# Masked activations kept in the scratch buffer `w_sb`, with the exact-threshold fallback moved after the fast masking

A Trainium2 kernel in raw Bass, reviewed for correctness before it was run.

## The reference

~~~python
import numpy as np
import jax
import jax.numpy as jnp
def _softmax(x, axis=-1):
    return jax.nn.softmax(x, axis=axis)
def _gelu(x):
    return jax.nn.gelu(x, approximate=True)
def _silu(x):
    return jax.nn.silu(x)
def _sigmoid(x):
    return jax.nn.sigmoid(x)
def _layernorm(x, axis=-1, eps=1e-05):
    m = jnp.mean(x, axis=axis, keepdims=True)
    v = jnp.var(x, axis=axis, keepdims=True)
    return (x - m) / jnp.sqrt(v + eps)
def _scatter_add(tgt, idx, src, axis=0):
    return tgt.at[idx].add(src)
def _segment_sum(src, seg, n):
    return jax.ops.segment_sum(src, seg, n)
kernel_name = 'mk_seq_postln_d1_jaxref_r4_28171b'
def setup_inputs(seed: int=0):
    np.random.seed(seed)
    _w = jnp.asarray
    def _L0_attn_setup():
        import jax, jax.numpy as jnp
        import numpy as np
        ETA = 0.01
        ALPHA = 0.95
        THRESHOLD = 1.0
        B, S, IN, OUT = (4, 512, 512, 512)
        def _reference_tuple_inner(x, W, target_W, delta_W):
            y = jnp.einsum('bsi,oi->bso', x, W + delta_W)
            predicted = jnp.einsum('bsi,oi->bso', x, target_W)
            teach = y - predicted
            surprise = jnp.mean(jnp.linalg.norm(teach, axis=-1))
            denom = jnp.float32(B * S)
            delta = jnp.einsum('bso,bsi->oi', teach, x) / denom
            new_delta_W = jnp.where(surprise > THRESHOLD, ALPHA * delta_W + ETA * delta, delta_W)
            return (y, new_delta_W)
        key = jax.random.key(seed)
        k1, k2, k3, k4 = jax.random.split(key, 4)
        bound = 1.0 / np.sqrt(IN)
        x = jax.random.normal(k1, (B, S, IN), dtype=jnp.float32)
        W = jax.random.uniform(k2, (OUT, IN), jnp.float32, -bound, bound)
        target_W = jax.random.uniform(k3, (OUT, IN), jnp.float32, -bound, bound)
        delta_W = 0.01 * jax.random.normal(k4, (OUT, IN), dtype=jnp.float32)
        return {'x': x, 'W': W, 'target_W': target_W, 'delta_W': delta_W}
    _L0_attn_in = _L0_attn_setup()
    def _L0_ffn_setup():
        import jax, jax.numpy as jnp
        import numpy as np
        TARGET_SPARSITY = 0.9
        LN_EPS = 1e-05
        def ternary_quant(W):
            scale = jnp.mean(jnp.abs(W))
            q = jnp.clip(jnp.round(W / (scale + 1e-08)), -1.0, 1.0) * scale
            return W + jax.lax.stop_gradient(q - W)
        def layernorm(x, gamma, beta):
            mu = jnp.mean(x, axis=-1, keepdims=True)
            var = jnp.var(x, axis=-1, keepdims=True)
            return (x - mu) * jax.lax.rsqrt(var + LN_EPS) * gamma + beta
        key = jax.random.key(seed)
        ks = jax.random.split(key, 3)
        B, S, D, N = (4, 512, 512, 2048)
        x = jax.random.normal(ks[0], (B, S, D), dtype=jnp.float32)
        W_syn = jax.random.normal(ks[1], (N, D), dtype=jnp.float32) * (1.0 / np.sqrt(D))
        b_syn = jnp.zeros((N,), dtype=jnp.float32)
        W_out = jax.random.normal(ks[2], (D, N), dtype=jnp.float32) * (1.0 / np.sqrt(N))
        b_out = jnp.zeros((D,), dtype=jnp.float32)
        gamma = jnp.ones((D,), dtype=jnp.float32)
        beta = jnp.zeros((D,), dtype=jnp.float32)
        return {'x': x, 'W_syn': W_syn, 'b_syn': b_syn, 'W_out': W_out, 'b_out': b_out, 'gamma': gamma, 'beta': beta}
    _L0_ffn_in = _L0_ffn_setup()
    _d = {'L0_attn_x': _L0_attn_in['x'], 'L0_attn_W': _L0_attn_in['W'], 'L0_attn_target_W': _L0_attn_in['target_W'], 'L0_attn_delta_W': _L0_attn_in['delta_W'], 'L0_ffn_W_syn': _L0_ffn_in['W_syn'], 'L0_ffn_b_syn': _L0_ffn_in['b_syn'], 'L0_ffn_W_out': _L0_ffn_in['W_out'], 'L0_ffn_b_out': _L0_ffn_in['b_out'], 'L0_ffn_gamma': _L0_ffn_in['gamma'], 'L0_ffn_beta': _L0_ffn_in['beta']}
    _x0 = _d['L0_attn_x']
    _d['L0_attn_x'] = jax.random.normal(jax.random.fold_in(jax.random.key(seed), 1), (8, 512, 512), dtype=_x0.dtype)
    del _x0
    return _d
def reference(L0_attn_x, L0_attn_W, L0_attn_target_W, L0_attn_delta_W, L0_ffn_W_syn, L0_ffn_b_syn, L0_ffn_W_out, L0_ffn_b_out, L0_ffn_gamma, L0_ffn_beta):
    def _L0_attn_ref(x, W, target_W, delta_W):
        import jax, jax.numpy as jnp
        import numpy as np
        ETA = 0.01
        ALPHA = 0.95
        THRESHOLD = 1.0
        B, S, IN, OUT = (4, 512, 512, 512)
        def _reference_tuple_inner(x, W, target_W, delta_W):
            y = jnp.einsum('bsi,oi->bso', x, W + delta_W)
            predicted = jnp.einsum('bsi,oi->bso', x, target_W)
            teach = y - predicted
            surprise = jnp.mean(jnp.linalg.norm(teach, axis=-1))
            denom = jnp.float32(B * S)
            delta = jnp.einsum('bso,bsi->oi', teach, x) / denom
            new_delta_W = jnp.where(surprise > THRESHOLD, ALPHA * delta_W + ETA * delta, delta_W)
            return (y, new_delta_W)
        return _reference_tuple_inner(x, W, target_W, delta_W)[0]
    def _L0_ffn_ref(x, W_syn, b_syn, W_out, b_out, gamma, beta):
        import jax, jax.numpy as jnp
        import numpy as np
        TARGET_SPARSITY = 0.9
        LN_EPS = 1e-05
        def ternary_quant(W):
            scale = jnp.mean(jnp.abs(W))
            q = jnp.clip(jnp.round(W / (scale + 1e-08)), -1.0, 1.0) * scale
            return W + jax.lax.stop_gradient(q - W)
        def layernorm(x, gamma, beta):
            mu = jnp.mean(x, axis=-1, keepdims=True)
            var = jnp.var(x, axis=-1, keepdims=True)
            return (x - mu) * jax.lax.rsqrt(var + LN_EPS) * gamma + beta
        B, S, D = x.shape
        N = W_syn.shape[0]
        x_flat = x.reshape(-1, D)
        z = x_flat @ ternary_quant(W_syn).T + b_syn
        k = max(1, int(N * (1.0 - TARGET_SPARSITY)))
        topv, _ = jax.lax.top_k(z, k)
        thresh = topv[:, -1:]
        hidden = jnp.where(z >= thresh, jax.nn.relu(z), 0.0)
        out = hidden @ ternary_quant(W_out).T + b_out
        out = out.reshape(B, S, D)
        return layernorm(x + out, gamma, beta)
    x = L0_attn_x
    x = _layernorm(x + _L0_attn_ref(x, L0_attn_W, L0_attn_target_W, L0_attn_delta_W), axis=-1)
    x = _layernorm(x + _L0_ffn_ref(x, L0_ffn_W_syn, L0_ffn_b_syn, L0_ffn_W_out, L0_ffn_b_out, L0_ffn_gamma, L0_ffn_beta), axis=-1)
    return x
_drawn_inputs = setup_inputs
def setup_inputs(seed=0):
    import zlib
    import numpy as np
    out = dict(_drawn_inputs(seed))
    spreads = {'L0_ffn_b_syn': (0.0, 0.1),
     'L0_ffn_b_out': (0.0, 0.1),
     'L0_ffn_gamma': (1.0, 0.2),
     'L0_ffn_beta': (0.0, 0.1)}
    factors = {}
    for name, (base, spread) in spreads.items():
        noise = np.random.default_rng([zlib.crc32(name.encode()), seed]).standard_normal(out[name].shape)
        drawn = base * np.exp(spread * noise) if base else spread * noise
        out[name] = jnp.asarray(drawn.astype(out[name].dtype))
    for name, factor in factors.items():
        out[name] = (out[name] * factor).astype(out[name].dtype)
    return out
~~~

## The kernel before

This version passed the check below.

Parts that the change does not touch are left out, as marked.

~~~python
import concourse.bass as bass
from concourse import mybir
from contextlib import ExitStack
FP32 = mybir.dt.float32
FP16 = mybir.dt.float16
I32 = mybir.dt.int32
ALU = mybir.AluOpType
ACT = mybir.ActivationFunctionType
AX = mybir.AxisListType.X
P = 128
TOK, D, N = 4096, 512, 2048
TILES = TOK // P
PAIRS = TILES // 2
KD = D // P
KN = N // P
QB = 4
HALF = N // 2
NZ = 256
BANK = 512
TOPK = max(1, int(N * (1.0 - 0.9)))
LN_EPS = 1e-5
H_LIMIT = 16384.0
X_SCALE = 512.0
U_SCALE = X_SCALE * X_SCALE
VAR_EPS = LN_EPS * X_SCALE * X_SCALE
ROUNDS = 5
SPREAD = 1.2945
MIDDLE = TOPK - 4.5
SIGN_MID = 2 * MIDDLE - N
SLOPE = 0.9 / (2 * N * 0.1755)
DAMP = 0.4
GATE = 8.5
LOWEST = -3.0e38
EARLY, BETWEEN = 30, 8
L_SEL, L_MM3, L_LN2, L_OUT = 2, 3, 4, 4
A_X, A_LN1, A_MM1 = 1, 3, 3
LAST = TILES - 1 + L_OUT
ZS, XS, OS = 6, 8, 3
TAIL = 4
# ... lines 40 to 43 left out
def postln_kernel(nc, x, xT, wT, dwT, w_synT, b_syn, w_outT, b_out, gamma, beta, out):
    ctx = ExitStack()
    with ctx:
        def sb(name, shape, dt=FP32):
            return ctx.enter_context(nc.sbuf_tensor(name, shape, dt))
        def pb(name, shape, dt=FP32):
            return ctx.enter_context(nc.psum_tensor(name, shape, dt))
        def sem(name):
            return ctx.enter_context(nc.semaphore(name))
# ... lines 53 to 69 left out
        xhT = sb("xhT", [P, 2, 2 * KD, P], FP16)
        z_sb = sb("z_sb", [P, ZS, N])
        w_sb = sb("w_sb", [P, N])
        hh = sb("hh", [P, 2, 2, N], FP16)
        hT = sb("hT", [P, 2, 2, KN, P], FP16)
        junk = sb("junk", [P, 2, N], FP16)
# ... lines 76 to 91 left out
        pick = sb("pick", [P, 2, 8])
        thr = sb("thr", [P, 2])
        hit = sb("hit", [P, 2])
        ok = sb("ok", [P, 2])
# ... lines 96 to 111 left out
        side = [hT[:, j, 1 - j, 8 * k:8 * (k + 1), :].rearrange("p k t -> p (k t)") for j in range(2) for k in range(2)]
        syn_in = [z_sb[:, k, :] for k in range(KD)]
        out_in = [hh[:, k, :, :].rearrange("p h n -> p (h n)").bitcast(FP32) for k in range(2)] + \
                 [z_sb[:, KD + k, :] for k in range(2)]
        dw_in = w_sb[:, :].rearrange("p (k n) -> p k n", k=KD)
        ident = y_sb[:, 0, 0:P]
        x_loaded = [sem(f"x_loaded{j}") for j in range(2)]
# ... lines 119 to 124 left out
        stored = [sem(f"stored{j}") for j in range(2)]
        pool_setup = sem("pool_setup")
        consts_made = sem("consts_made")
        weff_made = sem("weff_made")
        vecs_made = sem("vecs_made")
        abs_summed = sem("abs_summed")
        nnz_summed = sem("nnz_summed")
        part_summed = sem("part_summed")
        sums_ready = sem("sums_ready")
        scaled = sem("scaled")
        over = sem("over")
        t_syn_made = sem("t_syn_made")
        t_out_made = sem("t_out_made")
        setup_step = sem("setup_step")
        b_norm2 = sem("b_norm2")
        b_norm = sem("b_norm")
        sigma_var = sem("sigma_var")
        sigma_step = sem("sigma_step")
        u_ready = sem("u_ready")
        sq_done = [sem(f"sq_done{k}") for k in range(3)]
        r_mean = sem("r_mean")
        v_mean = sem("v_mean")
        ln_var = sem("ln_var")
        rs_ready = sem("rs_ready")
        b3_ready = sem("b3_ready")
        x1_ready = sem("x1_ready")
        x_hi = sem("x_hi")
        x_lo = sem("x_lo")
        xT_done = [sem(f"xT_done{j}") for j in range(2)]
        z_ready = sem("z_ready")
        z_evac = sem("z_evac")
        counted = sem("counted")
        t_first = sem("t_first")
        base_made = sem("base_made")
        t_second = sem("t_second")
        update_step = sem("update_step")
        updated = [sem(f"updated{r}") for r in (2, 3)]
        masked = sem("masked")
        max8_done = sem("max8_done")
        thr_made = sem("thr_made")
        selected = sem("selected")
        flag_ready = sem("flag_ready")
        flag_read = sem("flag_read")
        h_made = sem("h_made")
        h_hi = sem("h_hi")
        h_lo = sem("h_lo")
        hiT = [[sem(f"hiT{j}{i}") for i in range(j + 1)] for j in range(2)]
        loT = [[sem(f"loT{j}{i}") for i in range(j + 1)] for j in range(2)]
        x1b_made = sem("x1b_made")
        x1g_made = sem("x1g_made")
        m3_done = sem("m3_done")
        r_made = sem("r_made")
        centred = sem("centred")
        v_made = sem("v_made")
        y_ready = sem("y_ready")
        def ln_no(s):
            return s + A_LN1 + 1
        def count_no(t, r):
            s = t + (r == ROUNDS - 1)
            whole = 4 * upto(s - 1) + upto(s - 2)
            order = [0] * live(s) + [4] * live(s - 1) + [1, 2, 3] * live(s)
            if s == 1:
                order = [0, 1, 4, 2, 3]
            return whole + order.index(r) + 1
        def parts(t):
            return [slice(0, HALF), slice(HALF, N)] if t == TILES - 1 else [slice(0, N)]
        def chunks(cut):
            return slice(cut.start // P, cut.stop // P)
        def flag_at(t):
            if t < OS:
                return o_ps[t][0:1, 0:1]
            return z_ps[0:1, 1, 0:1]
        block = ctx.enter_context(nc.Block())
        @block.sync
        def _(sp):
            xT_v = xT.rearrange("(k p) t -> p k t", p=P)
            out_v = out.rearrange("(t p) d -> p t d", p=P)
            syn_v = w_synT.rearrange("(k p) n -> p k n", p=P)
            outw_v = w_outT.rearrange("(k p) d -> p k d", p=P)
            def load(pair):
                j = pair % 2
                wait(sp, u_ready, 2 * pair - 2)
                sp.dma_start(xT_sb[:, j, :, :], xT_v[:, :, pair * 2 * P:(pair + 1) * 2 * P]).then_inc(x_loaded[j], 16)
            def load_out(k):
                dst = out_in[k].rearrange("p (c d) -> p c d", d=D)
                sp.dma_start(dst, outw_v[:, QB * k:QB * (k + 1), :]).then_inc(out_loaded[k], 16)
            wT_v, dwT_v = (a.rearrange("(k p) n -> p k n", p=P) for a in (wT, dwT))
            for h in range(2):
                sp.dma_start(weff[:, 2 * h:2 * h + 2, :], wT_v[:, 2 * h:2 * h + 2, :]).then_inc(weff_loaded[h], 16)
                sp.dma_start(dw_in[:, 2 * h:2 * h + 2, :], dwT_v[:, 2 * h:2 * h + 2, :]).then_inc(weff_loaded[h], 16)
            load(0)
            sp.dma_start(b_in[:, :], b_syn.rearrange("(p a) -> p a", p=P)).then_inc(b_loaded, 16)
            for k in range(KD):
                sp.dma_start(syn_in[k], syn_v[:, k, :]).then_inc(syn_loaded[k], 16)
            def transpose_x(t):
                j = t % 2
                sp.wait_ge(x_hi, t + 1)
                sp.wait_ge(x_lo, t + 1)
                wait(sp, z_ready, 2 * t - 2)
                sp.dma_start_transpose(out=xhT[:, j, :, :], in_=xh[:, j, :, :].rearrange("p h d -> p (h d)"))\
                    .then_inc(xT_done[j], 16)
            def transpose_hi(t):
                j = t % 2
                for i, cut in enumerate(parts(t)):
                    sp.wait_ge(h_hi, t + 1 + i)
                    wait(sp, m3_done, t - 1)
                    sp.dma_start_transpose(out=hT[:, j, 0, chunks(cut), :], in_=hh[:, j, 0, cut]).then_inc(hiT[j][i], 16)
            def transpose_lo(t):
                j = t % 2
                for i, cut in enumerate(parts(t)):
                    sp.wait_ge(h_lo, t + 1 + i)
                    wait(sp, m3_done, t - 1)
                    sp.dma_start_transpose(out=hT[:, j, 1, chunks(cut), :], in_=hh[:, j, 1, cut]).then_inc(loT[j][i], 16)
            def store(t):
                j = t % 2
                sp.wait_ge(y_ready, t + 1)
                sp.dma_start(out_v[:, t:t + 1, :], y_sb[:, j:j + 1, :]).then_inc(stored[j], 16)
            transpose_x(0)
            sp.dma_start(bias_z[:, :], b_syn.rearrange("(a n) -> a n", a=1).broadcast_to([P, N]))\
                .then_inc(bsyn_loaded, 16)
            load(1)
            load_out(0)
            load_out(1)
            load_out(2)
            transpose_x(1)
            load_out(3)
            for k, src in enumerate((b_out, gamma, beta)):
                sp.dma_start(vecs[:, k, :], src.rearrange("(a n) -> a n", a=1).broadcast_to([P, D])).then_inc(vec_loaded, 16)
            load(2)
            for s in range(1, LAST + 2):
                if s % 2 and (s + 5) // 2 < PAIRS:
                    load((s + 5) // 2)
                if live(s + A_X):
                    transpose_x(s + A_X)
                if live(s - L_SEL):
                    transpose_hi(s - L_SEL)
                    transpose_lo(s - L_SEL)
                if live(s - 1 - L_OUT):
                    store(s - 1 - L_OUT)
            for j in range(2):
                sp.wait_ge(stored[j], 16 * (TILES // 2))
        @block.gpsimd
        def _(pool):
            g = nc.gpsimd
            made = 0
            for ap, value in ((ident, 0.0), (ones[:, :], 1.0), (cst[:, 0:3], -0.5), (cst[:, 3:4], 0.5),
                              (sums[:, :, :], 0.0), (ss[:, :, :], 0.0), (nmean[:, :, :], 0.0)):
                g.memset(ap, value).then_inc(pool_setup, 1)
# ... lines 273 to 283 left out
            def sigma():
# ... lines 285 to 287 left out
                g.tensor_scalar(start[:, 1:2], start[:, 0:1], SPREAD, sc[:, 17:18], ALU.mult, ALU.add).then_inc(sigma_step, 1)
                g.tensor_scalar(start[:, 2:3], start[:, 0:1], -SLOPE, None, ALU.mult).then_inc(sigma_step, 1)
                pool.wait_ge(sigma_step, 3)
                g.tensor_scalar(start[:, 3:4], start[:, 2:3], SIGN_MID, start[:, 1:2], ALU.mult, ALU.add).then_inc(sigma_step, 1)
                g.tensor_scalar(start[:, 4:5], start[:, 2:3], SIGN_MID, None, ALU.mult).then_inc(sigma_step, 1)
                pool.wait_ge(sigma_step, 5)
            def mean_r(t):
                pool.wait_ge(r_made, t + 1)
                wait(pool, sq_done[1], t - 1)
                g.tensor_scalar(nmean[:, 0, t % 2:t % 2 + 1], sums[:, 0, t % 2:t % 2 + 1], -1.0 / D, None, ALU.mult)\
                    .then_inc(r_mean, 1)
            def mean_v(t):
                pool.wait_ge(v_made, t + 1)
                wait(pool, sq_done[2], t - 1)
                g.tensor_scalar(nmean[:, 1, t % 2:t % 2 + 1], sums[:, 1, t % 2:t % 2 + 1], -1.0 / D, None, ALU.mult)\
                    .then_inc(v_mean, 1)
            def scales(s):
# ... lines 305 to 330 left out
            def update(t, r):
# ... lines 332 to 335 left out
                if r == 2:
                    pool.wait_ge(counted, count_no(t, 1))
                    made_old = step(g.tensor_scalar(old, signs[:, j, r - 1:r], SIGN_MID, None, ALU.add))
                    pool.wait_ge(update_step, made_old)
                pool.wait_ge(counted, count_no(t, r))
                crossed = step(g.tensor_scalar(q[0], signed, SIGN_MID, old, ALU.add, ALU.mult))
                made_dev = step(g.tensor_scalar(new, signed, SIGN_MID, None, ALU.add))
                pool.wait_ge(update_step, crossed)
                damp = step(g.tensor_scalar(q[1], q[0], 0.0, -DAMP, ALU.is_lt, ALU.mult))
                move = new
                if r == ROUNDS - 2:
                    pool.wait_ge(update_step, made_dev)
                    squared = step(g.tensor_scalar(q[2], new, new, None, ALU.mult))
                pool.wait_ge(update_step, damp)
                damped = step(g.tensor_scalar(slope[:, j, r:r + 1], q[1], before, before, ALU.mult, ALU.add))
# ... lines 351 to 390 left out
        def _(act):
            a_ = nc.scalar
            def sum_syn(k, i, n):
                act.wait_ge(syn_loaded[k], 16)
                wait(act, abs_summed, i - 1)
                a_.activation(junk[:, i % 2, 0:n], syn_in[k][:, 0:n], ACT.Abs, accum_out=psyn[:, k:k + 1]).then_inc(abs_summed, 1)
            def sign_syn(i):
                c, k = divmod(i, KD)
                act.wait_ge(scaled, 1)
                wait(act, t_syn_made, i - 3)
                a_.activation(side[i % 4], syn_in[k][:, c * HALF:(c + 1) * HALF], ACT.Sign, bias=sc[:, 2:3])\
                    .then_inc(over, 1)
            def sum_out(k):
                act.wait_ge(out_loaded[k], 16)
                act.wait_ge(nnz_summed, 1)
                act.wait_ge(abs_summed, 2 + k)
                a_.activation(junk[:, k % 2, :], out_in[k], ACT.Abs, accum_out=pout[:, k:k + 1]).then_inc(abs_summed, 1)
            def sum_nnz():
                act.wait_ge(t_syn_made, KD)
                act.wait_ge(abs_summed, 2)
                a_.activation(junk[:, 0, 0:KD * NZ].rearrange("p (k n) -> p k n", k=KD), t_syn[:, :, 0:NZ], ACT.Square,
                              accum_out=nsyn[:, :]).then_inc(nnz_summed, 1)
            def square1(s, t):
                act.wait_ge(u_ready, t + 1)
                wait(act, ln_var, ln_no(s - 2))
                wait(act, sq_done[0], t)
                a_.activation(junk_ln[:, 0, :], u_ps[:, :], ACT.Square, scale=1.0 / X_SCALE,
                              accum_out=ss[:, s % 2, 0:1]).then_inc(sq_done[0], 1)
            def square2(s, t):
                act.wait_ge(r_mean, t + 1)
                wait(act, ln_var, ln_no(s - 2))
                wait(act, sq_done[1], t)
                a_.activation(junk_ln[:, 1, :], o_ps[t % OS][:, :], ACT.Square, bias=nmean[:, 0, t % 2:t % 2 + 1],
                              accum_out=ss[:, s % 2, 1:2]).then_inc(sq_done[1], 1)
            def square3(s, t):
                act.wait_ge(v_mean, t + 1)
                wait(act, ln_var, ln_no(s - 2))
                wait(act, sq_done[2], t)
                a_.activation(junk_ln[:, 2, :], o_ps[t % OS][:, :], ACT.Square, bias=nmean[:, 1, t % 2:t % 2 + 1],
                              accum_out=ss[:, s % 2, 2:3]).then_inc(sq_done[2], 1)
            def count(t, r):
# ... lines 432 to 435 left out
                    act.wait_ge(nnz_summed, 1)
                    act.wait_ge(abs_summed, 4)
                    at = start[:, 1:2]
                else:
                    at = t_col[:, j, r:r + 1]
                    if r == 1:
                        act.wait_ge(t_first, t + 1)
                    elif r == 2:
                        act.wait_ge(t_second, t + 1)
                    else:
                        act.wait_ge(updated[r - 3], t + 1)
                    if r == ROUNDS - 1:
                        wait(act, selected, t - 1)
                n = count_no(t, r)
                wait(act, counted, n - 2)
                a_.activation(junk[:, n % 2, :], z_sb[:, t % ZS, :], ACT.Sign, bias=at, scale=-1.0,
                              accum_out=signs[:, j, r:r + 1]).then_inc(counted, 1)
            def first_step(t):
                act.wait_ge(counted, count_no(t, 0))
                a_.activation(t_col[:, t % 2, 1:2], signs[:, t % 2, 0:1], ACT.Identity,
                              bias=start[:, 3:4], scale=start[:, 2:3]).then_inc(t_first, 1)
            def second_step(t):
                act.wait_ge(counted, count_no(t, 1))
                act.wait_ge(base_made, t + 1)
                a_.activation(t_col[:, t % 2, 2:3], signs[:, t % 2, 1:2], ACT.Identity,
                              bias=base[:, t % 2:t % 2 + 1], scale=start[:, 2:3]).then_inc(t_second, 1)
            def ln1_out(s, t):
                act.wait_ge(rs_ready, ln_no(s))
                wait(act, x1g_made, t - XS + 1)
                a_.activation(x1s[:, t % XS, :], u_ps[:, :], ACT.Copy, scale=rs[:, s % 2, 0:1]).then_inc(x1_ready, 1)
            def hi_x(t):
                act.wait_ge(x1_ready, t + 1)
                wait(act, xT_done[t % 2], 16 * (t // 2))
                a_.activation(xh[:, t % 2, 0, :], x1s[:, t % XS, :], ACT.Copy).then_inc(x_hi, 1)
            def ln3_out(s, t):
                act.wait_ge(b3_ready, t + 1)
                wait(act, stored[t % 2], 16 * (t // 2))
                a_.activation(y_sb[:, t % 2, :], o_ps[t % OS][:, :], ACT.Identity, bias=b3[:, s % 2:s % 2 + 1],
                              scale=rs[:, s % 2, 2:3]).then_inc(y_ready, 1)
            def hi_h(t):
                wait(act, h_lo, t - 1)
                wait(act, hiT[t % 2][0], 16 * (t // 2))
                for i, cut in enumerate(parts(t)):
                    act.wait_ge(h_made, t + 1 + i)
                    a_.activation(hh[:, t % 2, 0, cut], z_sb[:, t % ZS, cut], ACT.Copy, scale=sc[:, 6:7]).then_inc(h_hi, 1)
            square1(-3, 0)
            ln1_out(-3, 0)
            hi_x(0)
            sum_syn(2, 0, N)
            sum_syn(3, 1, HALF)
            square1(-2, 1)
            sign_syn(0)
            sign_syn(1)
            sign_syn(2)
            ln1_out(-2, 1)
            hi_x(1)
            sign_syn(3)
            sign_syn(4)
            sum_nnz()
            for i in range(5, 8):
                sign_syn(i)
            sum_out(0)
            square1(-1, 2)
            sum_out(1)
            count(0, 0)
            first_step(0)
            ln1_out(-1, 2)
            hi_x(2)
            count(0, 1)
            second_step(0)
            square1(0, 3)
            count(0, 2)
            ln1_out(0, 3)
            count(0, 3)
            hi_x(3)
            for s in range(1, LAST + 1):
                l, e, a = s - L_MM3, s - L_OUT, s + A_LN1
                if live(s):
                    count(s, 0)
                if live(s):
                    first_step(s)
                if live(a):
                    square1(s, a)
                if s == TILES:
                    count(s - 1, 4)
                if live(l):
                    square2(s, l)
                if live(s - 1) and 1 < s < TILES:
                    count(s - 1, 4)
# ... lines 525 to 544 left out
        def _(dve):
# ... lines 546 to 575 left out
            def sum_syn(k, n0, i):
                dve.wait_ge(syn_loaded[k], 16)
                src = syn_in[k][:, n0:N]
                link(v.scalar_tensor_tensor(w_sb[:, n0:N], src, -1.0, src, ALU.mult, ALU.max, accum_out=psyn[:, i:i + 1]))
            def first_sums():
                dve.wait_ge(b_loaded, 16)
# ... lines 582 to 585 left out
            def syn_scale():
                dve.wait_ge(abs_summed, 2)
                v.tensor_reduce(part[:, 0:1], psyn[:, :], AX, ALU.add).then_inc(part_summed, 1)
                dve.wait_ge(sums_ready, 1)
                link(v.tensor_scalar(sc[:, 0:1], o_ps[0][:, 0:1], 1.0 / (N * D), None, ALU.mult))
                link(v.tensor_scalar(sc[:, 1:2], sc[:, 0:1], 1e-8, 0.5, ALU.add, ALU.mult))
                v.tensor_scalar(sc[:, 2:3], sc[:, 1:2], -1.0, None, ALU.mult).then_inc(scaled, 1)
                dve.wait_ge(scaled, 1)
                v.tensor_copy(sc[:, 16:17], o_ps[0][:, 2:3]).then_inc(b_norm2, 1)
                link(v.tensor_scalar(sc[:, 17:18], o_ps[0][:, 1:2], 1.0 / N, None, ALU.mult))
            def scaling():
                dve.wait_ge(b_norm, 1)
                link(v.scalar_tensor_tensor(sc[:, 4:5], sc[:, 0:1], float(D), sc[:, 3:4], ALU.mult, ALU.add))
                link(v.tensor_scalar(sc[:, 4:5], sc[:, 4:5], 1e-20, None, ALU.max))
                link(v.tensor_scalar(sc[:, 5:6].bitcast(I32), sc[:, 4:5].bitcast(I32), 0x7F800000, None,
                                     ALU.bitwise_and))
                link(v.reciprocal(sc[:, 6:7], sc[:, 5:6]))
                link(v.tensor_scalar(sc[:, 6:7], sc[:, 6:7], H_LIMIT, None, ALU.mult))
            def spread():
                v.tensor_scalar(sc[:, 7:8], sc[:, 0:1], 1.0 / X_SCALE, None, ALU.mult).then_inc(setup_step, 1)
                v.tensor_scalar(sc[:, 12:13], sc[:, 16:17], 1.0 / N, None, ALU.mult).then_inc(setup_step, 1)
                v.tensor_scalar(sc[:, 13:14], sc[:, 17:18], sc[:, 17:18], None, ALU.mult).then_inc(setup_step, 1)
                v.tensor_scalar(sc[:, 15:16], sc[:, 0:1], sc[:, 0:1], 1.0 / NZ, ALU.mult, ALU.mult).then_inc(setup_step, 1)
                nstep[0] += 4
                dve.wait_ge(setup_step, nstep[0])
                link(v.tensor_tensor(sc[:, 12:13], sc[:, 12:13], sc[:, 13:14], ALU.subtract))
                link(v.tensor_scalar(sc[:, 12:13], sc[:, 12:13], 0.0, None, ALU.max))
            def spread_out():
                dve.wait_ge(sums_ready, 2)
                v.scalar_tensor_tensor(sc[:, 14:15], o_ps[1][:, 0:1], sc[:, 15:16], sc[:, 12:13], ALU.mult, ALU.add)\
                    .then_inc(sigma_var, 1)
            def sum_out(k):
                dve.wait_ge(out_loaded[k], 16)
                link(v.scalar_tensor_tensor(w_sb[:, :], out_in[k], -1.0, out_in[k], ALU.mult, ALU.max,
                                            accum_out=pout[:, k:k + 1]))
            def out_part():
                dve.wait_ge(abs_summed, 4)
                v.tensor_reduce(part_out[:, :], pout[:, :], AX, ALU.add).then_inc(part_summed, 1)
            def out_scale():
                dve.wait_ge(sums_ready, 3)
                link(v.tensor_scalar(sc[:, 8:9], o_ps[2][:, 0:1], 1.0 / (N * D), None, ALU.mult))
                link(v.tensor_scalar(sc[:, 9:10], sc[:, 8:9], 1e-8, 0.5, ALU.add, ALU.mult))
                link(v.tensor_scalar(sc[:, 10:11], sc[:, 9:10], -1.0, None, ALU.mult))
                link(v.tensor_scalar(sc[:, 11:12], sc[:, 5:6], sc[:, 8:9], X_SCALE / H_LIMIT, ALU.mult, ALU.mult))
            def out_weights(k):
                wait(dve, t_out_made, k)
                link(v.tensor_scalar(neg_out, out_in[k], sc[:, 10:11], None, ALU.is_lt))
                v.scalar_tensor_tensor(t_out[:, QB * k:QB * (k + 1), :].rearrange("p c d -> p (c d)"), out_in[k],
                                       sc[:, 9:10], neg_out, ALU.is_gt, ALU.subtract).then_inc(t_out_made, 1)
            def scale_vecs():
                dve.wait_ge(vec_loaded, 48)
                v.tensor_scalar(vecs[:, :, :], vecs[:, :, :], X_SCALE, None, ALU.mult).then_inc(vecs_made, 1)
            def lo_h(t):
                j = t % 2
                wait(dve, loT[j][0], 16 * (t // 2))
                for i, cut in enumerate(parts(t)):
                    dve.wait_ge(h_hi, t + 1 + i)
                    v.scalar_tensor_tensor(hh[:, j, 1, cut], z_sb[:, t % ZS, cut], sc[:, 6:7], hh[:, j, 0, cut], ALU.mult,
                                           ALU.subtract).then_inc(h_lo, 1)
            def below(t):
                dve.wait_ge(updated[-1], t + 1)
                wait(dve, max8_done, t)
                z = z_sb[:, t % ZS, :]
                v.scalar_tensor_tensor(w_sb[:, :], z, t_col[:, t % 2, ROUNDS - 1:ROUNDS], z, ALU.is_le, ALU.mult)\
                    .then_inc(masked, 1)
            def top8(t):
                dve.wait_ge(masked, t + 1)
                v.max(out=m8[:, t % 2, :], in_=w_sb[:, :]).then_inc(max8_done, 1)
            def select(t):
                j = t % 2
                said = signs[:, j, ROUNDS - 1:ROUNDS]
                dve.wait_ge(max8_done, t + 1)
                dve.wait_ge(counted, count_no(t, 4))
                v.tensor_scalar(pick[:, j, :], place[:, :], said, None, ALU.is_equal, ALU.add,
                                accum_out=hit[:, j:j + 1]).then_inc(thr_made, 1)
                dve.wait_ge(thr_made, 2 * t + 1)
                v.scalar_tensor_tensor(ok[:, j:j + 1], m8[:, j, 0:1], t_col[:, j, ROUNDS - 1:ROUNDS], hit[:, j:j + 1],
                                       ALU.is_lt, ALU.mult).then_inc(selected, 1)
                v.scalar_tensor_tensor(pick[:, j, :], place[:, :], said, m8[:, j, :],
                                       ALU.is_equal, ALU.mult, accum_out=thr[:, j:j + 1]).then_inc(thr_made, 1)
            def evac(t, c):
                dve.wait_ge(z_ready, 2 * t + c + 1)
                if t == 0:
                    dve.wait_ge(bsyn_loaded, 16)
                if c == 0:
                    wait(dve, h_lo, t - ZS + 1)
                if t == KD:
                    dve.wait_ge(t_out_made, KD)
                v.scalar_tensor_tensor(z_sb[:, t % ZS, c * HALF:(c + 1) * HALF], z_ps[:, c, :], sc[:, 7:8],
                                       bias_z[:, c * HALF:(c + 1) * HALF], ALU.mult, ALU.add).then_inc(z_evac, 1)
            def lo_x(t):
                j = t % 2
                dve.wait_ge(x_hi, t + 1)
                wait(dve, xT_done[j], 16 * (t // 2))
                v.tensor_tensor(xh[:, j, 1, :], x1s[:, t % XS, :], xh[:, j, 0, :], ALU.subtract).then_inc(x_lo, 1)
            def general(t):
                j = t % 2
                dve.wait_ge(flag_ready, t + 1)
                v.tensor_copy(flag[:, :], flag_at(t)).then_inc(flag_read, 1)
                dve.wait_ge(flag_read, t + 1)
                good = dve.value_load(flag[0:1, 0:1], min_val=0, max_val=P)
                with dve.If(good != P):
                    v.tensor_copy(w_sb[:, :], z_sb[:, t % ZS, :])
                    dve.drain()
                    full, last = divmod(TOPK - 1, 8)
                    with dve.Fori(0, full):
                        v.max(out=m8[:, j, :], in_=w_sb[:, :])
                        dve.drain()
                        v.match_replace(out=w_sb[:, :], in_to_replace=m8[:, j, :], in_values=w_sb[:, :],
                                        imm_value=LOWEST)
                        dve.drain()
                    v.max(out=m8[:, j, :], in_=w_sb[:, :])
                    dve.drain()
                    v.tensor_scalar(thr[:, j:j + 1], m8[:, j, last:last + 1], 0.0, None, ALU.max)
                    dve.drain()
            def hidden(t):
                dve.wait_ge(thr_made, 2 * t + 2)
                for cut in parts(t):
                    z = z_sb[:, t % ZS, cut]
                    v.scalar_tensor_tensor(z, z, thr[:, t % 2:t % 2 + 1], z, ALU.is_ge, ALU.mult).then_inc(h_made, 1)
            def centre(s, t):
                dve.wait_ge(rs_ready, ln_no(s - 1))
                if t == 0:
                    dve.wait_ge(vecs_made, 1)
                v.scalar_tensor_tensor(o_ps[t % OS][:, :], o_ps[t % OS][:, :], nmean[:, 0, t % 2:t % 2 + 1], gamma_s,
                                       ALU.add, ALU.mult).then_inc(centred, 1)
            def add_v(s, t):
                dve.wait_ge(centred, t + 1)
                dve.wait_ge(x1g_made, t + 1)
                wait(dve, v_mean, t - 1)
                v.scalar_tensor_tensor(o_ps[t % OS][:, :], o_ps[t % OS][:, :], rs[:, (s - 1) % 2, 1:2], x1g[:, t % 2, :],
                                       ALU.mult, ALU.add, accum_out=sums[:, 1, t % 2:t % 2 + 1]).then_inc(v_made, 1)
            def add_r(t):
                dve.wait_ge(m3_done, t + 1)
                dve.wait_ge(x1b_made, t + 1)
                wait(dve, r_mean, t - 1)
                v.scalar_tensor_tensor(o_ps[t % OS][:, :], o_ps[t % OS][:, :], sc[:, 11:12], x1b[:, t % 2, :],
                                       ALU.mult, ALU.add, accum_out=sums[:, 0, t % 2:t % 2 + 1]).then_inc(r_made, 1)
            first_weights(0)
            first_weights(1)
            first_sums()
            sum_syn(0, 0, 0)
            lo_x(0)
            sum_syn(1, 0, 1)
            sum_syn(3, HALF, KD)
            syn_scale()
            for i in range(3):
                syn_weights(i)
            spread()
            syn_weights(3)
            lo_x(1)
            for i in range(4, 7):
                syn_weights(i)
            spread_out()
            evac(0, 0)
            syn_weights(7)
            evac(0, 1)
            scaling()
            sum_out(2)
            evac(1, 0)
            sum_out(3)
            out_part()
            lo_x(2)
            evac(1, 1)
            out_scale()
            out_weights(0)
            below(0)
            top8(0)
            out_weights(1)
            select(0)
            lo_x(3)
            evac(2, 0)
            general(0)
            hidden(0)
            scale_vecs()
            evac(2, 1)
            out_weights(2)
            lo_h(0)
            out_weights(3)
            for s in range(3, LAST + 1):
                f, l, d, a = s - L_SEL, s - L_MM3, s - L_LN2, s + A_X
                if s == 3:
                    evac(s, 0)
                if live(f):
                    below(f)
                    top8(f)
                if live(a):
                    lo_x(a)
                if live(f):
                    select(f)
                if live(d):
                    centre(s, d)
                if live(f):
                    general(f)
                    hidden(f)
                if live(d):
                    add_v(s, d)
                if live(s) and s > 3:
                    evac(s, 0)
                if live(f):
                    lo_h(f)
                if live(s):
                    evac(s, 1)
                if live(l):
                    add_r(l)
        @block.tensor
        def _(pe):
            mm = nc.tensor.matmul
            def mm1(t):
                j = (t // 2) % 2
                pe.wait_ge(x_loaded[j], 16 * (t // 4 + 1))
                wait(pe, x1_ready, t)
                for k in range(KD):
                    if t == 0:
                        pe.wait_ge(weff_made, k + 1)
                    last = mm(u_ps[:, :], xT_sb[:, j, k, (t % 2) * P:(t % 2 + 1) * P], weff[:, k, :],
                              start=k == 0, stop=k == KD - 1)
                last.then_inc(u_ready, 1)
            def mm2(t, c):
                j = t % 2
                if c == 0:
                    pe.wait_ge(xT_done[j], 16 * (t // 2 + 1))
                if c == 1 and OS <= t - L_SEL:
                    pe.wait_ge(flag_read, t - L_SEL + 1)
                wait(pe, z_evac, 2 * t + c - 1)
                for k in range(KD):
                    if t == 0:
                        pe.wait_ge(t_syn_made, c * KD + k + 1)
                    for h in range(2):
                        for b in range(HALF // BANK):
                            n0 = c * HALF + b * BANK
                            last = mm(z_ps[:, c, b * BANK:(b + 1) * BANK], xhT[:, j, h * KD + k, :],
                                      t_syn[:, k, n0:n0 + BANK], start=k == 0 and h == 0,
                                      stop=k == KD - 1 and h == 1)
                last.then_inc(z_ready, 1)
            def mm3_hi(t):
                j = t % 2
                wait(pe, y_ready, t - OS + 1)
                if t < OS:
                    pe.wait_ge(flag_read, t + 1)
                for i, cut in enumerate(parts(t)):
                    pe.wait_ge(hiT[j][i], 16 if i else 16 * (t // 2 + 1))
                    for c in range(cut.start // P, cut.stop // P):
                        mm(o_ps[t % OS][:, :], hT[:, j, 0, c, :], t_out[:, c, :], start=c == 0, stop=False)
            def mm3_lo(t):
                j = t % 2
                for i, cut in enumerate(parts(t)):
                    pe.wait_ge(loT[j][i], 16 if i else 16 * (t // 2 + 1))
                    for c in range(cut.start // P, cut.stop // P):
                        last = mm(o_ps[t % OS][:, :], hT[:, j, 1, c, :], t_out[:, c, :], start=False, stop=c == KN - 1)
                last.then_inc(m3_done, 1)
# ... lines 837 to 883 left out
_INS = ["x", "xT", "wT", "dwT", "w_synT", "b_syn", "w_outT", "b_out", "gamma", "beta"]
def kernel(L0_attn_x, L0_attn_W, L0_attn_target_W, L0_attn_delta_W, L0_ffn_W_syn, L0_ffn_b_syn, L0_ffn_W_out,
# ... lines 886 to 898 left out
    for name in _INS:
        a = np.ascontiguousarray(host[name])
        arrays[f"in_{name}"] = a
        args.append(nc.dram_tensor(f"in_{name}", a.shape, mybir.dt.from_np(a.dtype), kind="ExternalInput").ap())
    args.append(nc.dram_tensor("out_y", (TOK, D), FP32, kind="ExternalOutput").ap())
# ... lines 904 to 907 left out
~~~

## The change

The fast threshold is now applied as soon as `select` has produced it. `hidden` writes the masked activations into `w_sb` and leaves `z_sb` untouched, so the scalar engine can start its fp16 high half without waiting for the flag round trip. `general` then checks the flag. If any row missed, it recomputes the threshold, the masked tile and the high half, and a new semaphore `h_checked` releases the high-half transpose. Because `hi_h` and `lo_h` no longer read `z_sb`, `evac` may reuse its slot after `h_made` instead of `h_lo`.

~~~diff
--- before.py
+++ after.py
@@ -165,8 +165,9 @@
         selected = sem("selected")
         flag_ready = sem("flag_ready")
         flag_read = sem("flag_read")
         h_made = sem("h_made")
+        h_checked = sem("h_checked")
         h_hi = sem("h_hi")
         h_lo = sem("h_lo")
         hiT = [[sem(f"hiT{j}{i}") for i in range(j + 1)] for j in range(2)]
         loT = [[sem(f"loT{j}{i}") for i in range(j + 1)] for j in range(2)]
@@ -224,8 +225,9 @@
                 sp.dma_start_transpose(out=xhT[:, j, :, :], in_=xh[:, j, :, :].rearrange("p h d -> p (h d)"))\
                     .then_inc(xT_done[j], 16)
             def transpose_hi(t):
                 j = t % 2
+                sp.wait_ge(h_checked, t + 1)
                 for i, cut in enumerate(parts(t)):
                     sp.wait_ge(h_hi, t + 1 + i)
                     wait(sp, m3_done, t - 1)
                     sp.dma_start_transpose(out=hT[:, j, 0, chunks(cut), :], in_=hh[:, j, 0, cut]).then_inc(hiT[j][i], 16)
@@ -476,9 +478,9 @@
                 wait(act, h_lo, t - 1)
                 wait(act, hiT[t % 2][0], 16 * (t // 2))
                 for i, cut in enumerate(parts(t)):
                     act.wait_ge(h_made, t + 1 + i)
-                    a_.activation(hh[:, t % 2, 0, cut], z_sb[:, t % ZS, cut], ACT.Copy, scale=sc[:, 6:7]).then_inc(h_hi, 1)
+                    a_.activation(hh[:, t % 2, 0, cut], w_sb[:, cut], ACT.Copy, scale=sc[:, 6:7]).then_inc(h_hi, 1)
             square1(-3, 0)
             ln1_out(-3, 0)
             hi_x(0)
             sum_syn(2, 0, N)
@@ -639,13 +641,14 @@
                 j = t % 2
                 wait(dve, loT[j][0], 16 * (t // 2))
                 for i, cut in enumerate(parts(t)):
                     dve.wait_ge(h_hi, t + 1 + i)
-                    v.scalar_tensor_tensor(hh[:, j, 1, cut], z_sb[:, t % ZS, cut], sc[:, 6:7], hh[:, j, 0, cut], ALU.mult,
+                    v.scalar_tensor_tensor(hh[:, j, 1, cut], w_sb[:, cut], sc[:, 6:7], hh[:, j, 0, cut], ALU.mult,
                                            ALU.subtract).then_inc(h_lo, 1)
             def below(t):
                 dve.wait_ge(updated[-1], t + 1)
                 wait(dve, max8_done, t)
+                wait(dve, h_lo, t)
                 z = z_sb[:, t % ZS, :]
                 v.scalar_tensor_tensor(w_sb[:, :], z, t_col[:, t % 2, ROUNDS - 1:ROUNDS], z, ALU.is_le, ALU.mult)\
                     .then_inc(masked, 1)
             def top8(t):
@@ -667,9 +670,9 @@
                 dve.wait_ge(z_ready, 2 * t + c + 1)
                 if t == 0:
                     dve.wait_ge(bsyn_loaded, 16)
                 if c == 0:
-                    wait(dve, h_lo, t - ZS + 1)
+                    wait(dve, h_made, t - ZS + 1)
                 if t == KD:
                     dve.wait_ge(t_out_made, KD)
                 v.scalar_tensor_tensor(z_sb[:, t % ZS, c * HALF:(c + 1) * HALF], z_ps[:, c, :], sc[:, 7:8],
                                        bias_z[:, c * HALF:(c + 1) * HALF], ALU.mult, ALU.add).then_inc(z_evac, 1)
@@ -677,16 +680,24 @@
                 j = t % 2
                 dve.wait_ge(x_hi, t + 1)
                 wait(dve, xT_done[j], 16 * (t // 2))
                 v.tensor_tensor(xh[:, j, 1, :], x1s[:, t % XS, :], xh[:, j, 0, :], ALU.subtract).then_inc(x_lo, 1)
+            def hidden(t):
+                dve.wait_ge(thr_made, 2 * t + 2)
+                for cut in parts(t):
+                    z = z_sb[:, t % ZS, cut]
+                    v.scalar_tensor_tensor(w_sb[:, cut], z, thr[:, t % 2:t % 2 + 1], z, ALU.is_ge, ALU.mult).then_inc(h_made, 1)
             def general(t):
                 j = t % 2
+                z = z_sb[:, t % ZS, :]
                 dve.wait_ge(flag_ready, t + 1)
                 v.tensor_copy(flag[:, :], flag_at(t)).then_inc(flag_read, 1)
                 dve.wait_ge(flag_read, t + 1)
                 good = dve.value_load(flag[0:1, 0:1], min_val=0, max_val=P)
                 with dve.If(good != P):
-                    v.tensor_copy(w_sb[:, :], z_sb[:, t % ZS, :])
+                    dve.wait_ge(h_hi, t + len(parts(t)))
+                    dve.drain()
+                    v.tensor_copy(w_sb[:, :], z)
                     dve.drain()
                     full, last = divmod(TOPK - 1, 8)
                     with dve.Fori(0, full):
                         v.max(out=m8[:, j, :], in_=w_sb[:, :])
@@ -697,13 +708,13 @@
                     v.max(out=m8[:, j, :], in_=w_sb[:, :])
                     dve.drain()
                     v.tensor_scalar(thr[:, j:j + 1], m8[:, j, last:last + 1], 0.0, None, ALU.max)
                     dve.drain()
-            def hidden(t):
-                dve.wait_ge(thr_made, 2 * t + 2)
-                for cut in parts(t):
-                    z = z_sb[:, t % ZS, cut]
-                    v.scalar_tensor_tensor(z, z, thr[:, t % 2:t % 2 + 1], z, ALU.is_ge, ALU.mult).then_inc(h_made, 1)
+                    v.scalar_tensor_tensor(w_sb[:, :], z, thr[:, j:j + 1], z, ALU.is_ge, ALU.mult)
+                    dve.drain()
+                    v.tensor_scalar(hh[:, j, 0, :], w_sb[:, :], sc[:, 6:7], None, ALU.mult)
+                    dve.drain()
+                dve.sem_inc(h_checked, 1)
             def centre(s, t):
                 dve.wait_ge(rs_ready, ln_no(s - 1))
                 if t == 0:
                     dve.wait_ge(vecs_made, 1)
@@ -754,10 +765,10 @@
             out_weights(1)
             select(0)
             lo_x(3)
             evac(2, 0)
+            hidden(0)
             general(0)
-            hidden(0)
             scale_vecs()
             evac(2, 1)
             out_weights(2)
             lo_h(0)
@@ -775,10 +786,10 @@
                     select(f)
                 if live(d):
                     centre(s, d)
                 if live(f):
+                    hidden(f)
                     general(f)
-                    hidden(f)
                 if live(d):
                     add_v(s, d)
                 if live(s) and s > 3:
                     evac(s, 0)
~~~

## The check

The check is the build for the chip, then a run in the instruction-level simulator with its race detector on. The run must end, and the outputs must be finite and agree with the reference within bounds. The ways it can end:

A. it passes
B. a data race: two accesses to the same memory (SBUF, PSUM or DRAM) that nothing orders, a PSUM bank conflict among them
C. a semaphore race: a wait that different increments can meet, or an increment or clear that is not ordered with a wait and can change what the wait sees
D. deadlock or hang: instructions wait on each other for ever, whether the build finds the cycle, the simulator stops, or the run times out
E. NaN or inf turns up in an output or on the way
F. wrong values: finite, but they differ from the reference by more than the check allows
G. a read of memory that was never written or still holds another tile's data, or an access out of bounds
H. the build refuses the kernel: no space, an operand or instruction that the hardware rules do not allow, or a check of the builder such as low-precision accumulation
I. the chip stops the program with an error

## The review, before the run

**`w_sb`, now live from `hidden` to `lo_h`.** This carries the most risk, because `w_sb` was short-lived scratch before.
- Writers per tile are `below(t)`, `hidden(t)` and, in the fallback, `general(t)`. Readers are `top8`, `hi_h` on ACT, `lo_h` and, in the fallback, `general(t)`.
- `top8(t)` before `hidden(t)`: `select` holds `dve.wait_ge(max8_done, t + 1)`. Safe.
- `hidden(t)` to `hi_h(t)`: `act.wait_ge(h_made, t + 1 + i)`. Safe for both halves of tile 31.
- `hidden(t)` to `lo_h(t)`: the wait on `h_hi` implies `h_made` through ACT. Safe.
- `hi_h(t)` and `lo_h(t)` before `below(t+1)`: the new `wait(dve, h_lo, t)` covers both, since `lo_h` itself waited on `h_hi`. Tiles 0..30 add one each, so `below(31)` needs 31 and gets 31.
- In the main loop only `general(f)`, `add_v` and `evac(s, 0)` come between `hidden(f)` and `lo_h(f)`. Neither `add_v` nor `evac(s, 0)` touches `w_sb`; `general(f)` does only in the fallback.

**Least trusted place.** In the prologue, `out_weights(2)` runs between `hidden(0)` and `lo_h(0)` and writes `neg_out`, whose definition is not shown. If it aliased `w_sb`, tile 0 would be spoiled. The old version argues against that. `out_weights(1)` writes `neg_out` right after `top8(0)` with no `max8_done` wait, and `below(0)` follows `out_weights(0)` with no `t_out_made` wait. Elsewhere this author guards such same-engine reuse, as in `wait(dve, t_out_made, k)`. An alias would probably have been caught already.

**`z_sb` slots.** `evac(t)` overwrites tile t-6 and now waits for `h_made` ≥ t-5.
- The remaining readers of that slot are the counts, `below`, `hidden` and the fallback.
- `select` waited on the fifth count, `top8` waited on `masked`, and `hidden` carries `h_made`.
- The fallback's reads are drained and come earlier on the same queue.
- At t=31 the wait is 26, below the tile whose masking is split. Safe.

**`hh` high half.**
- ACT writes it after waiting on `hiT` for tile t-2 and on `h_lo` ≥ t-1.
- The fallback rewrites it only after `dve.wait_ge(h_hi, t + len(parts(t)))`. That is t+1, or 33 for tile 31, which is exactly the final total of `h_hi`.
- `dve.drain()` precedes `sem_inc`, so the increment is valid as a completion signal. The PSUM page of the Trainium skill warns that a sequencer-only increment alone is not one.
- `transpose_hi` waits on both `h_checked` and `h_hi`.
- In the prologue, `hh[:, 0]` is also `out_in[0]`. `out_weights(1)` waits for `t_out_made` ≥ 1 before `hidden(0)`, so its read is finished.

**Semaphore counts.** `h_checked` is incremented once per tile, outside the `If`, by DVE only, and is waited at t+1. `h_made` and `h_hi` keep their totals of 33. No fallback path adds to them.

**Deadlock.**
- On the normal path the old chain was flag, `general`, `hidden`, `hi_h`, transpose. The new chain is a subset plus `h_checked`, so it adds no cycle.
- On the fallback path DVE waits for `hi_h(t)` earlier than `lo_h` would. ACT's `count(s, 0)` needs `evac(s, 1)`, and `evac(s, 1)` follows `lo_h(s-2)`. So `hi_h(s-2)` must already sit in an earlier ACT iteration, whose inputs come from DVE iteration s-1 or before.

**`thr` and `m8`.** `hidden` waits for `thr_made` ≥ 2t+2, so `select` is done before the fallback overwrites either. A row with no hit gets `thr` 0, which gives a finite relu, and the fallback then replaces it. `z` is no longer modified in place, so the exact search still sees the original values.

**Numerics.** The expressions are unchanged. The fallback's fp16 high half uses the same scale `sc[:, 6:7]` as ACT, and `lo_h` subtracts whatever was stored.

**Build.** One extra semaphore and ordinary operand shapes. `dve.sem_inc` is not used in the visible earlier code, a small risk.

A 0.84, B 0.05, C 0.02, D 0.02, E 0.01, F 0.03, G 0.01, H 0.02, I 0.00

Forecast: A

## The result

The version passed the check. It also gave the right result on a Trainium2 chip.

## An earlier try

An earlier version of this change failed with a data race:

~~~text
RaceCondition: Single-core race (core 0)
WRITE(w_sb) without proper synchronization with prior op READ(w_sb) which is DVE instruction #98, but this WRITE is only synchronized with DVE instructions through #97.
Prior Instruction I-4066 : DVE TensorScalarPtr wait:S[h_hi]>=2 out=[dt.float16@hh_set+6144:[[8192, 128], [1, 2048]]] in=[dt.float32@w_sb_set:[[2048, 128], [1, 2048]], dt.float32@sc_set+6:[[20, 128], [1, 1]], dt.float16@hh_set+4096:[[8192, 128], [1, 2048]]] op0=AluOpType.mult reverse0=False op1=AluOpType.subtract reverse1=False apply_transpose=False is_tensor_scalar_addr=False is_scalar_tensor_tensor=True is_tensor_tensor_scan=False negate_second_output=False  update:S[h_lo]++1
Current Instruction I-4074 : DVE TensorScalarPtr wait:S[max8_done]>=2 out=[dt.float32@w_sb_set:[[2048, 128], [1, 2048]]] in=[dt.float32@z_sb_set+4096:[[12288, 128], [1, 2048]], dt.float32@t_col_set+4:[[10, 128], [1, 1]], dt.float32@z_sb_set+4096:[[12288, 128], [1, 2048]]] op0=AluOpType.is_le reverse0=False op1=AluOpType.mult reverse1=False apply_transpose=False is_tensor_scalar_addr=False is_scalar_tensor_tensor=True is_tensor_tensor_scan=False negate_second_output=False  update:S[masked]++1
~~~

From that version to this one:

~~~diff
--- before.py
+++ after.py
@@ -641,18 +641,19 @@
                 j = t % 2
                 wait(dve, loT[j][0], 16 * (t // 2))
                 for i, cut in enumerate(parts(t)):
                     dve.wait_ge(h_hi, t + 1 + i)
                     v.scalar_tensor_tensor(hh[:, j, 1, cut], w_sb[:, cut], sc[:, 6:7], hh[:, j, 0, cut], ALU.mult,
                                            ALU.subtract).then_inc(h_lo, 1)
             def below(t):
                 dve.wait_ge(updated[-1], t + 1)
                 wait(dve, max8_done, t)
+                wait(dve, h_lo, t)
                 z = z_sb[:, t % ZS, :]
                 v.scalar_tensor_tensor(w_sb[:, :], z, t_col[:, t % 2, ROUNDS - 1:ROUNDS], z, ALU.is_le, ALU.mult)\
                     .then_inc(masked, 1)
             def top8(t):
                 dve.wait_ge(masked, t + 1)
                 v.max(out=m8[:, t % 2, :], in_=w_sb[:, :]).then_inc(max8_done, 1)
             def select(t):
                 j = t % 2
                 said = signs[:, j, ROUNDS - 1:ROUNDS]
~~~

## Which parts matter

Each of these was run through the same check:

- the change without its part at lines 228 to 480 (from `for i, cut in enumerate(parts(t)):`) of the kernel before: passed the check
- the change without its part at lines 688 to 705 (from `v.tensor_copy(w_sb[:, :], z_sb[:, t % ZS, :])`) of the kernel before: deadlocked ("DeadlockException: Deadlock detected! / simulate(): machine quiescent with 41 timeline(s) still parked — deadlock: /   core 0 I-2359: parked on SemWait { wait: SyncWait { sync_type: semaphore, id: 149, ant_name: Some("z_evac"), wait_mode: sem_ge_imm, wait_value: Some(8), wait_reg: None }, receive_overhead_ns: 4 }")

## Why

**Reuse of `w_sb` on the vector engine.** Outside the fallback, `w_sb` used to be free once `top8` had read it. Now `hidden(t)` fills it, and `hi_h(t)` on ACT and `lo_h(t)` on DVE read it, before `below(t+1)` overwrites it. The line that orders this is `wait(dve, h_lo, t)` in `below`.

The earlier try decides the point, because this line is its only difference.
- In the report, the prior op waits `h_hi` ≥ 2, so it is `lo_h(1)`.
- The current op waits `max8_done` ≥ 2 and reads `z_sb` at 4096 = 2 × 2048, so it is `below(2)`.
- `lo_h(1)` comes first in the DVE stream, but the detector counted that order as synchronised only through instruction #97, and the read was #98.

`max8_done` ≥ 2 shows only that `top8(1)` finished, and that runs before `lo_h(1)`. With `h_lo` ≥ 2, `lo_h(1)` has finished. Its own `h_hi` wait means that ACT's read has finished too.

**`z_sb` slots.** `evac(t)` now waits for `h_made` ≥ t−5. That is enough because `lo_h` no longer reads `z_sb`, and `hidden` follows the counts, `below` and `top8` through `select`'s waits.

**`h_checked`.** `dve.sem_inc(h_checked, 1)` stands outside the `If`, so it fires once per tile, and `transpose_hi(t)` needs t+1.

The run without lines 688 to 705 drops this increment along with the fallback tail, and it deadlocked.
- The SP trip s = 2 issues `transpose_x(3)` and then parks in `transpose_hi(0)`, on `sp.wait_ge(h_checked, t + 1)`. No printed line increments the semaphore in that version.
- Behind it in SP order stand `transpose_lo(0)`, `load(4)`, `transpose_x(4)` and every store. `mm3_hi(0)` needs `hiT[0][0]` ≥ 16 and cannot start.
- The parked `z_evac` ≥ 8 wait needs `evac(3, 1)`, the eighth increment. The message names no engine, and the PE order is in lines left out, so the links from SP to that waiter are not settled.

That version also keeps the old `hidden` defined after the new one, so the in-place form would be called. It is not a clean test of the fallback.

**High half and transposes.** The run without lines 228 to 480 made `hi_h` read the unmasked `z_sb` and dropped the `h_checked` wait, and it passed. The arithmetic explains this.
- For an unselected element `lo_h` computes 0 × scale − hi, which is −hi and exactly representable in fp16. The high and low products then cancel in the fp32 accumulation, up to rounding.
- For a selected element z and `w_sb` hold the same value.
- `evac(t, 0)` stays safe there, because `lo_h(t−3)` one trip earlier already waited for `h_hi` ≥ t−2, past `hi_h(t−6)`.

So reading `w_sb` in `hi_h` is not what makes this check pass.

**Fallback.** When a row misses, `general` rewrites `hh[:, j, 0, :]` after `h_hi` has reached t + `len(parts(t))`, and drains before the increment. Without the `h_checked` wait, nothing printed would order that write against the SP transpose. No race was reported in that run, which fits the branch not being taken on this data but does not prove it. The fallback's values, its early wait on `h_hi` and its freedom from deadlock are therefore not shown by any run above.

**A small slip.** Waiting on `h_made` or `max8_done` in `below` instead of `h_lo` would leave the `lo_h` read uncovered, as in the earlier try (the `h_made` form was not run).

## On a chip

The pass does not show that the fallback branch ever ran, and the chip's right result does not either; the fallback's correctness rests on the code alone. The VectorE page of the Trainium skill says that a vector instruction that reads what the one before it wrote can read stale data when no semaphore stands between them, so order on one engine is not always enough on silicon. The earlier try's fault is a write after a read, which that page does not measure. All printed transposing DMAs are issued from SP, which keeps them on one stream, so the corruption between two transposing streams that the skill's DMA page describes does not arise among them.

## The review in hindsight

The forecast was right. The deciding step was to list every reader of `w_sb` and check `hi_h` and `lo_h` against one wait: "the new `wait(dve, h_lo, t)` covers both, since `lo_h` itself waited on `h_hi`". The earlier try confirms that this is the critical line.

Naming `neg_out` as the least trusted place was fair, since its definition is left out. The pass shows that no harmful overlap was found.

One step is loose. The deadlock paragraph says that the ACT iteration that holds `hi_h(s-2)` has "inputs" that "come from DVE iteration s-1 or before". `hi_h(s-2)` itself waits on `h_made`, which `hidden(s-2)` raises in DVE trip s. The fallback's wait on `h_hi` could not be met if `hidden(f)` did not stand before `general(f)` in that trip. The review should have named that order, printed in the last hunk. Whether ACT's other waits before `hi_h(f)` are free of a cycle also depends on lines left out. No run above is known to take that branch.

## What to carry to other kernels

When scratch becomes a buffer with a longer life, list every reader and check that the next writer's waits cover each of them, directly or through another reader's own wait, even a reader on the same engine; the earlier try raced for want of exactly that wait. A new release semaphore must be raised on every path, here outside the `If`; the run that lost the increment deadlocked. A part that can be left out without failing may be masked by the arithmetic or belong to a branch that the data may never take, so a pass says little about it.
